# Softmax normalisation moved ahead of the output projection for the last head pair, with both heads accumulated in one PSUM region

A Trainium2 kernel in raw Bass, reviewed for correctness before it was run.

## The reference

~~~python
import numpy as np
import jax
import jax.numpy as jnp
def _softmax(x, axis=-1):
    return jax.nn.softmax(x, axis=axis)
def _gelu(x):
    return jax.nn.gelu(x, approximate=True)
def _silu(x):
    return jax.nn.silu(x)
def _sigmoid(x):
    return jax.nn.sigmoid(x)
def _layernorm(x, axis=-1, eps=1e-05):
    m = jnp.mean(x, axis=axis, keepdims=True)
    v = jnp.var(x, axis=axis, keepdims=True)
    return (x - m) / jnp.sqrt(v + eps)
def _scatter_add(tgt, idx, src, axis=0):
    return tgt.at[idx].add(src)
def _segment_sum(src, seg, n):
    return jax.ops.segment_sum(src, seg, n)
kernel_name = 'mk_seq_preln_d2_jaxref_r8_b4906e'
def setup_inputs(seed: int=0):
    np.random.seed(seed)
    _w = jnp.asarray
    def _L0_attn_setup():
        import jax, jax.numpy as jnp
        import numpy as np
        ROPE_BASE = 10000.0
        ROPE_SCALE = 1.0
        ATTN_SCALE = 0.08838834764831845
        WINDOW = 128
        EPS = 1e-06
        def rms_norm(x, scale):
            var = jnp.mean(jnp.square(x), axis=-1, keepdims=True)
            return x * jax.lax.rsqrt(var + EPS) * scale
        def apply_rope(x, positions):
            H = x.shape[-1]
            frac = jnp.arange(0, H, 2, dtype=jnp.float32) / H
            timescale = ROPE_BASE ** frac
            sinusoid = positions[..., None].astype(jnp.float32) / timescale
            sinusoid = sinusoid / ROPE_SCALE
            sin = jnp.sin(sinusoid)[:, :, None, :]
            cos = jnp.cos(sinusoid)[:, :, None, :]
            x1, x2 = jnp.split(x, 2, axis=-1)
            return jnp.concatenate([x1 * cos - x2 * sin, x2 * cos + x1 * sin], axis=-1).astype(x.dtype)
        key = jax.random.key(seed)
        ks = jax.random.split(key, 4)
        B, T, D, N, K, H = (1, 512, 256, 16, 8, 128)
        return {'x': jax.random.normal(ks[0], (B, T, D), jnp.float32), 'q_kernel': jax.random.normal(ks[1], (N, D, H), jnp.float32) * D ** (-0.5), 'kv_kernel': jax.random.normal(ks[2], (2, K, D, H), jnp.float32) * D ** (-0.5), 'out_kernel': jax.random.normal(ks[3], (N, H, D), jnp.float32) * (N * H) ** (-0.5), 'q_norm_scale': jnp.ones((H,), jnp.float32), 'k_norm_scale': jnp.ones((H,), jnp.float32)}
    _L0_attn_in = _L0_attn_setup()
    def _L0_ffn_setup():
        import jax, jax.numpy as jnp
        import numpy as np
        def _sparsify_2to4(h):
            B, S, I = h.shape
            g = h.reshape(B, S, I // 4, 4)
            a = jnp.abs(g)
            _, idx = jax.lax.top_k(a, 2)
            pos = jnp.arange(4)
            mask = (pos == idx[..., 0:1]) | (pos == idx[..., 1:2])
            return (g * mask.astype(g.dtype)).reshape(B, S, I)
        key = jax.random.key(seed)
        k1, k2, k3, k4 = jax.random.split(key, 4)
        B, S, H, I = (4, 256, 256, 1024)
        x = jax.random.normal(k1, (B, S, H), dtype=jnp.float32)
        w_gate = jax.random.normal(k2, (H, I), dtype=jnp.float32) / np.sqrt(H)
        w_up = jax.random.normal(k3, (H, I), dtype=jnp.float32) / np.sqrt(H)
        w_down = jax.random.normal(k4, (I, H), dtype=jnp.float32) / np.sqrt(I)
        return {'x': x, 'w_gate': w_gate, 'w_up': w_up, 'w_down': w_down}
    _L0_ffn_in = _L0_ffn_setup()
    def _L1_attn_setup():
        import jax, jax.numpy as jnp
        import numpy as np
        key = jax.random.key(seed)
        ks = jax.random.split(key, 5)
        B, S, D = (1, 512, 256)
        H, Dh = (16, 128)
        scale = 1.0 / np.sqrt(D).astype(np.float32)
        return {'x': jax.random.normal(ks[0], (B, S, D), dtype=jnp.float32), 'W_K': jax.random.normal(ks[1], (H, Dh, D), dtype=jnp.float32) * scale, 'W_Q': jax.random.normal(ks[2], (H, Dh, D), dtype=jnp.float32) * scale, 'W_V': jax.random.normal(ks[3], (H, Dh, D), dtype=jnp.float32) * scale, 'W_O': jax.random.normal(ks[4], (D, H * Dh), dtype=jnp.float32) * scale}
    _L1_attn_in = _L1_attn_setup()
    def _L1_ffn_setup():
        import jax, jax.numpy as jnp
        import numpy as np
        B, S, D, H = (4, 256, 256, 1024)
        def fwht(x):
            orig_shape = x.shape
            n = orig_shape[-1]
            x = x.reshape(-1, n)
            h = 1
            while h < n:
                xb = x.reshape(-1, n // (2 * h), 2, h)
                a = xb[:, :, 0, :]
                b = xb[:, :, 1, :]
                x = jnp.stack([a + b, a - b], axis=2).reshape(-1, n)
                h *= 2
            scale = jnp.asarray(1.0 / np.sqrt(n), dtype=x.dtype)
            return (x * scale).reshape(orig_shape)
        key = jax.random.key(seed)
        kx, k1, k2, k3 = jax.random.split(key, 4)
        x = jax.random.normal(kx, (B, S, D), dtype=jnp.float32)
        W1 = jax.random.normal(k1, (H, D), dtype=jnp.float32) * (1.0 / np.sqrt(D))
        W2 = jax.random.normal(k2, (D, H), dtype=jnp.float32) * (1.0 / np.sqrt(H))
        W3 = jax.random.normal(k3, (H, D), dtype=jnp.float32) * (1.0 / np.sqrt(D))
        return {'x': x, 'W1': W1, 'W2': W2, 'W3': W3}
    _L1_ffn_in = _L1_ffn_setup()
    _d = {'L0_attn_x': _L0_attn_in['x'], 'L0_attn_q_kernel': _L0_attn_in['q_kernel'], 'L0_attn_kv_kernel': _L0_attn_in['kv_kernel'], 'L0_attn_out_kernel': _L0_attn_in['out_kernel'], 'L0_attn_q_norm_scale': _L0_attn_in['q_norm_scale'], 'L0_attn_k_norm_scale': _L0_attn_in['k_norm_scale'], 'L0_ffn_w_gate': _L0_ffn_in['w_gate'], 'L0_ffn_w_up': _L0_ffn_in['w_up'], 'L0_ffn_w_down': _L0_ffn_in['w_down'], 'L1_attn_W_K': _L1_attn_in['W_K'], 'L1_attn_W_Q': _L1_attn_in['W_Q'], 'L1_attn_W_V': _L1_attn_in['W_V'], 'L1_attn_W_O': _L1_attn_in['W_O'], 'L1_ffn_W1': _L1_ffn_in['W1'], 'L1_ffn_W2': _L1_ffn_in['W2'], 'L1_ffn_W3': _L1_ffn_in['W3']}
    _x0 = _d['L0_attn_x']
    _d['L0_attn_x'] = jax.random.normal(jax.random.fold_in(jax.random.key(seed), 1), (4, 256, 256), dtype=_x0.dtype)
    del _x0
    return _d
def reference(L0_attn_x, L0_attn_q_kernel, L0_attn_kv_kernel, L0_attn_out_kernel, L0_attn_q_norm_scale, L0_attn_k_norm_scale, L0_ffn_w_gate, L0_ffn_w_up, L0_ffn_w_down, L1_attn_W_K, L1_attn_W_Q, L1_attn_W_V, L1_attn_W_O, L1_ffn_W1, L1_ffn_W2, L1_ffn_W3):
    def _L0_attn_ref(x, q_kernel, kv_kernel, out_kernel, q_norm_scale, k_norm_scale):
        import jax, jax.numpy as jnp
        import numpy as np
        ROPE_BASE = 10000.0
        ROPE_SCALE = 1.0
        ATTN_SCALE = 0.08838834764831845
        WINDOW = 128
        EPS = 1e-06
        def rms_norm(x, scale):
            var = jnp.mean(jnp.square(x), axis=-1, keepdims=True)
            return x * jax.lax.rsqrt(var + EPS) * scale
        def apply_rope(x, positions):
            H = x.shape[-1]
            frac = jnp.arange(0, H, 2, dtype=jnp.float32) / H
            timescale = ROPE_BASE ** frac
            sinusoid = positions[..., None].astype(jnp.float32) / timescale
            sinusoid = sinusoid / ROPE_SCALE
            sin = jnp.sin(sinusoid)[:, :, None, :]
            cos = jnp.cos(sinusoid)[:, :, None, :]
            x1, x2 = jnp.split(x, 2, axis=-1)
            return jnp.concatenate([x1 * cos - x2 * sin, x2 * cos + x1 * sin], axis=-1).astype(x.dtype)
        B, T, D = x.shape
        N, _, H = q_kernel.shape
        K = kv_kernel.shape[1]
        G = N // K
        q = jnp.einsum('btd,ndh->btnh', x, q_kernel)
        kv = jnp.einsum('bsd,ckdh->cbskh', x, kv_kernel)
        k, v = (kv[0], kv[1])
        q = rms_norm(q, q_norm_scale)
        k = rms_norm(k, k_norm_scale)
        positions = jnp.broadcast_to(jnp.arange(T)[None, :], (B, T))
        q = apply_rope(q, positions)
        k = apply_rope(k, positions)
        i = jnp.arange(T)[:, None]
        j = jnp.arange(T)[None, :]
        mask = (j <= i) & (i - j < WINDOW)
        qg = q.reshape(B, T, K, G, H)
        logits = jnp.einsum('btkgh,bskh->bkgts', qg * ATTN_SCALE, k)
        logits = jnp.where(mask[None, None, None], logits, jnp.finfo(logits.dtype).min)
        probs = jax.nn.softmax(logits, axis=-1)
        enc = jnp.einsum('bkgts,bskh->btkgh', probs, v).reshape(B, T, N, H)
        return jnp.einsum('btnh,nhd->btd', enc, out_kernel)
    def _L0_ffn_ref(x, w_gate, w_up, w_down):
        import jax, jax.numpy as jnp
        import numpy as np
        def _sparsify_2to4(h):
            B, S, I = h.shape
            g = h.reshape(B, S, I // 4, 4)
            a = jnp.abs(g)
            _, idx = jax.lax.top_k(a, 2)
            pos = jnp.arange(4)
            mask = (pos == idx[..., 0:1]) | (pos == idx[..., 1:2])
            return (g * mask.astype(g.dtype)).reshape(B, S, I)
        h = jax.nn.silu(jnp.einsum('bsh,hi->bsi', x, w_gate)) * jnp.einsum('bsh,hi->bsi', x, w_up)
        h_sparse = _sparsify_2to4(h)
        return jnp.einsum('bsi,ih->bsh', h_sparse, w_down)
    def _L1_attn_ref(x, W_K, W_Q, W_V, W_O):
        import jax, jax.numpy as jnp
        import numpy as np
        b, pos, d_model = x.shape
        d_head = W_K.shape[1]
        k = jnp.einsum('ihd,bpd->biph', W_K, x)
        q = jnp.einsum('ihd,bpd->biph', W_Q, x)
        v = jnp.einsum('ihd,bpd->biph', W_V, x)
        scores = jnp.einsum('biph,biqh->biqp', k, q)
        mask = jnp.tril(jnp.ones((pos, pos), dtype=x.dtype))
        masked = scores * mask - jnp.float32(10000000000.0) * (1.0 - mask)
        attn = jax.nn.softmax(masked / jnp.sqrt(jnp.float32(d_head)), axis=-1)
        z = jnp.einsum('biqp,biph->biqh', attn, v)
        z_flat = jnp.transpose(z, (0, 2, 1, 3)).reshape(b, pos, -1)
        out = jnp.einsum('df,bqf->bqd', W_O, z_flat)
        return out
    def _L1_ffn_ref(x, W1, W2, W3):
        import jax, jax.numpy as jnp
        import numpy as np
        B, S, D, H = (4, 256, 256, 1024)
        def fwht(x):
            orig_shape = x.shape
            n = orig_shape[-1]
            x = x.reshape(-1, n)
            h = 1
            while h < n:
                xb = x.reshape(-1, n // (2 * h), 2, h)
                a = xb[:, :, 0, :]
                b = xb[:, :, 1, :]
                x = jnp.stack([a + b, a - b], axis=2).reshape(-1, n)
                h *= 2
            scale = jnp.asarray(1.0 / np.sqrt(n), dtype=x.dtype)
            return (x * scale).reshape(orig_shape)
        up_gate = jnp.einsum('bsd,hd->bsh', x, W1)
        up_lin = jnp.einsum('bsd,hd->bsh', x, W3)
        hidden = jax.nn.silu(up_gate) * up_lin
        hidden = fwht(hidden)
        out = jnp.einsum('bsh,dh->bsd', hidden, W2)
        return out
    x = L0_attn_x
    x = x + _L0_attn_ref(_layernorm(x, axis=-1), L0_attn_q_kernel, L0_attn_kv_kernel, L0_attn_out_kernel, L0_attn_q_norm_scale, L0_attn_k_norm_scale)
    x = x + _L0_ffn_ref(_layernorm(x, axis=-1), L0_ffn_w_gate, L0_ffn_w_up, L0_ffn_w_down)
    x = x + _L1_attn_ref(_layernorm(x, axis=-1), L1_attn_W_K, L1_attn_W_Q, L1_attn_W_V, L1_attn_W_O)
    x = x + _L1_ffn_ref(_layernorm(x, axis=-1), L1_ffn_W1, L1_ffn_W2, L1_ffn_W3)
    return x
_drawn_inputs = setup_inputs
def setup_inputs(seed=0):
    import zlib
    import numpy as np
    out = dict(_drawn_inputs(seed))
    spreads = {'L0_attn_q_norm_scale': (1.0, 0.2), 'L0_attn_k_norm_scale': (1.0, 0.2)}
    factors = {}
    for name, (base, spread) in spreads.items():
        noise = np.random.default_rng([zlib.crc32(name.encode()), seed]).standard_normal(out[name].shape)
        drawn = base * np.exp(spread * noise) if base else spread * noise
        out[name] = jnp.asarray(drawn.astype(out[name].dtype))
    for name, factor in factors.items():
        out[name] = (out[name] * factor).astype(out[name].dtype)
    return out
~~~

## The kernel before

This version passed the check below.

Parts that the change does not touch are left out, as marked.

~~~python
from contextlib import ExitStack
import concourse.bass as bass
from concourse import mybir
F32 = mybir.dt.float32
F32R = mybir.dt.float32r
BF16 = mybir.dt.bfloat16
U8, U16 = mybir.dt.uint8, mybir.dt.uint16
ALU = mybir.AluOpType
ACT = mybir.ActivationFunctionType
P = 128
D = 256
NC = D // P
TOK = 1024
TILES = TOK // P
DH = 128
PAIRS = 8
UNITS = 8 * PAIRS
HID = 1024
LN_EPS = 1e-5
RMS_EPS = 1e-6
ATTN_SCALE = 0.08838834764831845
ROPE_BASE = 10000.0
HIGH = 3.0e38
MASKED = -1.0e30
WA = (1024, 1536)
WA_FFN = 2048
WB = 512
WB_FFN = 1024
FIRST_SLOT, LOOP_FROM, LOOP_STEP, LOOPS, LAST_SLOT = -5, 11, 16, 3, 70
FIRST_TAIL = UNITS - 8 + 7
TAIL_SLOT = UNITS - 4
SECOND_OUTPUT_FROM, SECOND_OUTPUT_TQ = UNITS - 10, UNITS - 6
FIRST_SPLIT, SPLIT_VALUES = (8, 0), UNITS - 8
SPLIT_SCORES = 8
FIRST_MEANS = LOOP_FROM + 3
FIRST_B = (0, 1, 2, 4)
WARM_UP = (11, 2, 3)
HI_HI, HI_LO, LO_HI = (0, 0), (0, 1), (1, 0)
PASSES = (HI_HI, HI_LO, LO_HI)
def live(it, c):
    return it is not None or 0 <= c < UNITS
def need(eng, sem, it, c, per=1):
    if it is not None:
        eng.wait_ge(sem, it * (LOOP_STEP * per) + max(c, 1))
    elif c > 0:
        eng.wait_ge(sem, c)
def need_pairs(eng, sem, it, c, per_pair):
    if it is not None:
        eng.wait_ge(sem, it * (2 * per_pair) + c)
    elif c > 0:
        eng.wait_ge(sem, c)
def in_parts(L, it, m):
    return it is not None or FIRST_SPLIT[L] <= m < SPLIT_VALUES
def build(nc, x_in, wa, wax, wb, wdown0, w2t, consts, scales, out):
    with ExitStack() as ctx:
        def sb(name, shape, dt=F32):
            return ctx.enter_context(nc.sbuf_tensor(name, shape, dt))
        def sem(name):
            return ctx.enter_context(nc.semaphore(name))
        bank = [ctx.enter_context(nc.psum_tensor(f"bank{i}", [P, 512], F32)) for i in range(8)]
        S_BANK, PJ_BANK, TQ_BANK, PT_BANK, O_BANK, OP_BANK = 0, 2, 4, 5, 6, 7
# ... lines 62 to 67 left out
        with ExitStack() as whole:
            def sb1(name, shape):
                return whole.enter_context(nc.sbuf_tensor(name, shape, F32))
# ... lines 71 to 87 left out
        qk1 = qk[:, :, :].rearrange("p a t -> p (a t)").rearrange("p (s w x) -> p s w x", s=2, w=4)
        def q_part(part, hh):
            return q_parts[:, 2 * hh + part, :]
        def k_part(part, hh, half):
            return ((k_gate[:, 0, :], k_gate[:, 1, :]), (k_last[:, 0, :], k_last[:, 1, :]),
                    (k_raw0[:, :], k_raw1[:, :]), (k_v[:, 0, :], k_v[:, 1, :]))[2 * hh + part][half]
        v0 = v[:, 0, :, :].rearrange("p t d -> p (t d)").rearrange("p (s t d) -> p s t d", s=2, t=TILES)
        def v_plain(L, slot, t):
            if L == 0:
                return v0[:, slot, t, :]
# ... lines 98 to 128 left out
        with ExitStack() as feed_forward:
            work = feed_forward.enter_context(nc.sbuf_tensor("work", [P, 2560], F32))
# ... lines 131 to 138 left out
        with ExitStack() as first_layer:
            def sb0(name, shape):
                return first_layer.enter_context(nc.sbuf_tensor(name, shape, F32))
# ... lines 142 to 144 left out
            sin_t = sb0("sin_t", [P, 2, 3, DH])
        v_early = sb("v_early", [P, 2, 2, 512], F32R)
        turned = [turned0, sb("turned1", [P, 2, 2, 256], F32R)]
        def v_part(L, part, slot, e):
            if L == 0:
                return b_w[slot][part][:, WB + e * DH:WB + (e + 1) * DH]
            if e < 2:
                return v_early[:, slot, part, e * D:(e + 1) * D]
            return b_w[slot][part][:, WB + (e - 2) * D:WB + (e - 1) * D]
        w2_b = work[:, 0:8 * D].rearrange("p (a d) -> p a d", d=D)
        s_x = [sem(f"x_loaded{i}") for i in range(5)]
        s_ident, s_rope, s_mask = sem("identity_loaded"), sem("rotation_loaded"), sem("masks_loaded")
        s_scl, s_w2 = sem("scales_loaded"), sem("w2_loaded")
        s_zero, s_half, s_scq = (sem(n) for n in ("zero_set", "half_set", "qscale_made"))
        s_sin, s_cos, s_second = (sem(n) for n in ("sin_made", "cos_made", "second_head_tables"))
        ln = {n: sem("ln_" + n) for n in ("stats", "mv", "ve", "r", "xn", "turned", "hi", "lo")}
        names = ("scores", "max", "exp", "rinv", "pt", "ptev", "pv", "ehi", "elo", "op", "opadd0", "opadd",
                 "proj", "vproj", "qkev", "vev", "sq", "ms", "rp", "rot", "radd", "roped", "tq", "tqev",
                 "a0hi", "a0", "ahi", "a", "bhi", "b", "ptlo", "vlo", "qklo", "tqlo")
        at = [{n: sem(f"L{L}_{n}") for n in names} for L in range(2)]
        raw_as = [[sem(f"L{L}_raw_a{s}") for s in range(2)] for L in range(2)]
        raw_bs = [[sem(f"L{L}_raw_b{s}") for s in range(2)] for L in range(2)]
        fnames = ("whi", "w", "gate", "up", "silu", "h", "abs", "cmp", "hs", "hi", "lo", "whi2", "w2", "down", "xadd")
        ff = [{n: sem(f"F{f}_{n}") for n in fnames} for f in range(2)]
        s_late, s_late_hi, s_late_lo = (sem("late_columns_" + n) for n in ("loaded", "high", "low"))
        s_bf, s_hadmm, s_hadev = (sem(n) for n in ("butterfly", "had_product", "w2_made"))
        s_blank = sem("blank_set")
        s_out = sem("stored")
        def ffn_pieces(f):
            rest, main = WA_FFN - WA[f], WA[f]
            late = [[(f"x{s}", s, main + c, c) for c in range(0, rest, 512)] for s in range(2)]
            first = [("a9", 1, c, c) for c in range(0, main, 512)]
            ps = first + late[1] if f == 0 else late[0] + late[1] + first
            if f == 1:
                ps += [(f"b{s}", s, c, c) for s in range(2) for c in (0, 512)]
            return ps
        pieces = [ffn_pieces(f) for f in range(2)]
        POOL_PIECES = 2
# ... lines 183 to 195 left out
        def ln_dve_ve(dve, st, t):
            dve.wait_ge(ln["mv"], 8 * st + t + 1)
            nc.vector.tensor_scalar(ln_ve[:, t:t + 1], ln_mv[:, t, 1:2], LN_EPS, None, ALU.add).then_inc(ln["ve"], 1)
        def ln_dve_stats(dve, st, *tiles):
            for step in (ln_dve_bn, ln_dve_aggr, ln_dve_ve):
# ... lines 201 to 206 left out
        def ln_dve_aggr_two(dve, st, t):
# ... lines 208 to 210 left out
            nc.vector.tensor_scalar(ln_ve[:, t:t + 2].unsqueeze(2), ln_mv[:, t:t + 2, 1:2], LN_EPS, None,
                                    ALU.add).then_inc(ln["ve"], 2)
        def ln_pool_two(pool, st, t):
            pool.wait_ge(ln["ve"], 8 * st + t + 2)
# ... lines 215 to 226 left out
        def ln_pe(pe, st, t, bk):
            i = 8 * st + t
            pe.wait_ge(ln["xn"], i + 1)
            for c in range(NC):
                mm = pe.transpose(bank[bk][:, c * P:(c + 1) * P], xn[:, t % 4, c * P:(c + 1) * P], ident)
            mm.then_inc(ln["turned"], 1)
        def ln_act(act, st, t, bk):
            i = 8 * st + t
# ... lines 235 to 237 left out
        def ln_dve_lo(dve, st, t, bk):
# ... lines 239 to 241 left out
            nc.vector.tensor_tensor(xT[1][:, :, t * P:(t + 1) * P], src, xT[0][:, :, t * P:(t + 1) * P].bitcast(F32),
                                    ALU.subtract).then_inc(ln["lo"], 1)
        def output_bank(m):
            if m < SECOND_OUTPUT_FROM or m % 2:
                return bank[OP_BANK]
            return bank[TQ_BANK if m >= SECOND_OUTPUT_TQ else PJ_BANK]
        def pe_scores(pe, L, it, c):
            s = at[L]
            if live(it, c):
# ... lines 251 to 273 left out
                else:
                    mm = pe.matmul(ps[:, 128:384], qk1[:, 1, q, ts], qk1[:, :, k, ts], start=True, stop=True)
                mm.then_inc(s["scores"], 1)
        def pe_output(pe, L, it, c):
            s = at[L]
            m = c - 6
            if live(it, m):
                t, slot = m % 8, (m // 8) % 2
                need(pe, s["elo"], it, m - t % 2 + 2)
                if t == 0:
                    need_pairs(pe, s["b"], it, 4 * (m // 8 + 1), 4)
                if m == SECOND_OUTPUT_FROM:
                    pe.wait_ge(s["rot" if L == 0 else "qkev"], UNITS - 1)
                    if L == 1:
                        pe.wait_ge(s["qklo"], UNITS - 1 - SPLIT_SCORES)
                    if L == 0:
                        pe.wait_ge(s["vlo"], (UNITS - FIRST_SPLIT[0]) // 2)
                elif m == SECOND_OUTPUT_TQ:
                    pe.wait_ge(s["tqev" if L == 0 else "vev"], UNITS)
                    if L == 1:
                        pe.wait_ge(s["vlo"], UNITS // 2)
                    else:
                        pe.wait_ge(s["tqlo"], UNITS - SPLIT_SCORES)
                elif m > SECOND_OUTPUT_FROM:
                    pe.wait_ge(s["opadd"], m - 1)
                else:
                    need(pe, s["opadd"], it, m)
                for h in range(2):
                    for i, (l, r) in enumerate(PASSES):
                        mm = pe.matmul(output_bank(m)[:, h * D:(h + 1) * D], enc[l][:, h, t * P:(t + 1) * P],
                                       b_w[slot][r][:, h * D:(h + 1) * D], start=i == 0, stop=i == 2)
                mm.then_inc(s["op"], 1)
        def pe_turn_probs(pe, L, it, c):
            s = at[L]
            m = c - 2
            if live(it, m):
                need(pe, s["exp"], it, 2 * m + 2, 2)
                need(pe, s["ptev"], it, m)
                if it is not None or m > FIRST_SPLIT[L]:
                    need(pe, s["ptlo"], it, (m if it is not None else min(m, SPLIT_VALUES)) - FIRST_SPLIT[L])
                for j in range(3):
                    mm = pe.transpose(bank[PT_BANK][:, j * P:(j + 1) * P], probs[:, m % 4, j * P:(j + 1) * P], ident)
                mm.then_inc(s["pt"], 1)
        def pe_values(pe, L, it, c):
            s = at[L]
            m = c - 3
            if live(it, m):
                u = m % 8
                b, hh = u // 2, u % 2
                vc = 0 if L == 0 else hh * DH
                need(pe, s["ptev"], it, m + 1)
                need(pe, s["vev"], it, m - hh + 2)
                need(pe, s["elo"], it, m)
                if in_parts(L, it, m):
                    need(pe, s["ptlo"], it, m + 1 - FIRST_SPLIT[L])
                    need_pairs(pe, s["vlo"], it, (m - hh + 2 - FIRST_SPLIT[L]) // 2, 4)
# ... lines 330 to 337 left out
        def pe_turn_heads(pe, L, it, c):
            s = at[L]
            if L == 0:
                m = c + 3
                if live(it, m):
# ... lines 343 to 346 left out
                    for j in range(3):
                        mm = pe.transpose(bank[TQ_BANK][:, j * P:(j + 1) * P], rot_a[:, m % 2, j * P:(j + 1) * P], ident)
                    mm.then_inc(s["tq"], 1)
        def pe_warm_up(pe, n):
            for _ in range(n):
                pe.matmul(bank[S_BANK][:, :], blank[:, 0:P], blank[:, 0:512], start=True, stop=True)
        def pe_slot(pe, L, it, c):
# ... lines 354 to 364 left out
            if live(it, m):
                t, slot = m % 8, (m // 8) % 2
                if t == 0:
                    if it is None and m == 0:
                        if L == 1:
                            pe.wait_ge(s["a0"], 4)
                    else:
                        need_pairs(pe, s["a"], it, 4 * (m // 8), 4)
# ... lines 373 to 376 left out
                if L == 0:
# ... lines 378 to 383 left out
                    for i, (g, (l, r)) in enumerate(order):
                        if it is None and m < 2 and g == 0:
                            if (l, r) == HI_HI:
                                pe.wait_ge(s["a0hi"], 1)
                            elif (l, r) == HI_LO:
                                if m == 0:
                                    pe_warm_up(pe, WARM_UP[2])
                                pe.wait_ge(s["a0"], 1)
                            pe.wait_ge(ln["lo" if l else "hi"], m + 1)
                        mm = pe.matmul(ps[:, :], xT[l][:, g, t * P:(t + 1) * P], a_w[slot][r][:, g * 512:(g + 1) * 512],
                                       start=i == 0, stop=i == 5)
                else:
# ... lines 396 to 399 left out
                    for i, (g, (l, r)) in enumerate([(g, p) for g in range(NC) for p in PASSES]):
                        mm = pe.matmul(ps[:, :], a_w[slot][l][:, g * 768 + w * P:g * 768 + (w + 1) * P],
                                       xT[r][:, g, half * 512:(half + 1) * 512], start=i == 0, stop=i == 5)
                mm.then_inc(s["proj"], 1)
            if L == 0 and it is None and c in (-2, 0):
                for t in (c + 6, c + 7):
# ... lines 406 to 408 left out
            if L == 1:
                m = c + 5
                if live(it, m):
# ... lines 412 to 416 left out
                    for i, (g, (l, r)) in enumerate([(g, p) for g in range(NC) for p in PASSES]):
                        mm = pe.matmul(bank[TQ_BANK][:, 0:D], xT[l][:, g, t * P:(t + 1) * P],
                                       a_w[slot][r][:, g * 768 + 512:(g + 1) * 768], start=i == 0, stop=i == 5)
                    mm.then_inc(s["vproj"], 1)
            pe_turn_probs(pe, L, it, c)
            pe_values(pe, L, it, c)
# ... lines 423 to 435 left out
        def act_slot(act, L, it, c):
# ... lines 437 to 440 left out
            if live(it, m):
# ... lines 442 to 444 left out
                need(act, s["op"], it, m - hh - 6)
                nc.scalar.copy(enc[0][:, hh, b * D:(b + 1) * D], bank[O_BANK][:, 0:D]).then_inc(s["ehi"], 1)
            m = c + 4
            if live(it, m):
# ... lines 449 to 459 left out
                else:
# ... lines 461 to 466 left out
                    if it is None and m < SPLIT_SCORES:
                        nc.scalar.copy(dst, src).then_inc(s["qkev"], 1)
                    else:
                        nc.scalar.copy(dst[:, 0, :, :], src[:, 0, :, :])
# ... lines 471 to 491 left out
            if L == 0:
                m = c + 2
                if live(it, m):
                    t = m % 8
                    need(act, s["tq"], it, m + 1)
                    need(act, s["scores"], it, m - t % 2 - 6)
                    src = bank[TQ_BANK][:, 0:384].rearrange("p (a t) -> p a t", a=3)
                    ts, odd = slice(t // 2 * P, (t // 2 + 1) * P), t % 2
                    if it is None and m < SPLIT_SCORES:
                        nc.scalar.copy(qk1[:, odd, 0:3, ts], src).then_inc(s["tqev"], 1)
                    else:
                        nc.scalar.copy(k0_parts[:, 0, t * P:(t + 1) * P], src[:, 2, :])
                        if odd:
                            nc.scalar.copy(q_parts[:, 0:2, ts], src[:, 0:2, :]).then_inc(s["tqev"], 1)
                        else:
                            nc.scalar.copy(qk1[:, 0, 0:3, ts], src).then_inc(s["tqev"], 1)
            if L == 0 and it is None and UNITS - 2 <= c < UNITS:
                act_late_hi(act, c - UNITS + 2)
            if c >= TAIL_SLOT:
                act_turned(act, L, it, c - 2)
            if live(it, c):
                need(act, s["pt"], it, c - 3)
                for r, (c0, c1) in enumerate(((0, 128), (128, 384))):
                    need(act, s["max"], it, 2 * c + 1 + r, 2)
                    nc.scalar.activation(probs[:, c % 4, c0:c1], scores[:, c % 2, c0:c1], ACT.Exp,
                                         bias=negmax[:, c % 2, r:r + 1], scale=-1.0,
                                         accum_out=rowsum[:, c % 16, r:r + 1]).then_inc(s["exp"], 1)
        def dve_rinv(dve, L, it, c):
            s, m = at[L], c - 2
            if live(it, m) and m % 2 == 0:
                need(dve, s["exp"], it, 2 * m + 4, 2)
                u = m % 16
                nc.vector.reciprocal(rinv[:, u:u + 2, :], rowsum[:, u:u + 2, :]).then_inc(s["rinv"], 1)
        def dve_residual(dve, L, it, c, hh):
            s, m = at[L], c - 7
            if live(it, m):
                if hh == 0:
                    need(dve, s["op"], it, m + 1)
                    need_pairs(dve, s["rinv"], it, m // 2 + 1, 4)
                else:
                    need(dve, s["opadd0"], it, m + 1)
                u, r = (m - m % 2 + hh) % 16, m % 2
                nc.vector.scalar_tensor_tensor(out=x[:, m % 8, :], in0=output_bank(m)[:, hh * D:(hh + 1) * D],
                                               scalar=rinv[:, u, r:r + 1], in1=x[:, m % 8, :], op0=ALU.mult,
                                               op1=ALU.add).then_inc(s["opadd" if hh else "opadd0"], 1)
        def dve_enc_lo(dve, L, it, c):
            s, m = at[L], c - 4
            if live(it, m):
                w = m % 8
                need(dve, s["ehi"], it, m + 1)
                dst = slice((w // 2) * D, (w // 2 + 1) * D)
                nc.vector.tensor_tensor(enc[1][:, w % 2, dst], bank[O_BANK][:, 0:D], enc[0][:, w % 2, dst].bitcast(F32),
                                        ALU.subtract).then_inc(s["elo"], 1)
        def dve_turned_lo(dve, L, it, m):
            s = at[L]
            if live(it, m) and in_parts(L, it, m):
                need(dve, s["ptev"], it, m + 1)
                nc.vector.tensor_tensor(turned[L][:, 1, m % 2, :], bank[PT_BANK][:, 0:256], turned[L][:, 0, m % 2, :].bitcast(F32),
                                        ALU.subtract).then_inc(s["ptlo"], 1)
        def dve_scores_wait(dve, L, it, c):
            s = at[L]
# ... lines 553 to 566 left out
        def dve_heads_lo(dve, L, it, c):
            s, m = at[L], c + 2
            if L == 0 and (it is not None or SPLIT_SCORES <= m < UNITS):
# ... lines 570 to 575 left out
                nc.vector.tensor_tensor(k0_parts[:, 1, t * P:(t + 1) * P], bank[TQ_BANK][:, 256:384],
                                        k0_parts[:, 0, t * P:(t + 1) * P].bitcast(F32), ALU.subtract).then_inc(s["tqlo"], 1)
        def dve_slot(dve, L, it, c):
            s = at[L]
            if c < TAIL_SLOT:
                dve_residual(dve, L, it, c, 0)
                dve_rinv(dve, L, it, c)
                dve_residual(dve, L, it, c, 1)
                dve_turned_lo(dve, L, it, c - 3)
                dve_scores_wait(dve, L, it, c)
                dve_enc_lo(dve, L, it, c)
                dve_maxima(dve, L, it, c)
                dve_heads_lo(dve, L, it, c)
            else:
                if c < UNITS:
                    dve_residual(dve, L, it, c, 0)
                    dve_enc_lo(dve, L, it, c)
                    dve_heads_lo(dve, L, it, c)
                    dve_residual(dve, L, it, c, 1)
                    dve_scores_wait(dve, L, it, c)
                    dve_maxima(dve, L, it, c)
                    dve_rinv(dve, L, it, c)
                return
            m = c + 4
            if live(it, m):
                t = m % 8
                if L == 1 and (it is not None or m >= SPLIT_SCORES):
                    need(dve, s["qkev"], it, m + 1)
                    half, w = t // 4, t % 4
                    if w % 2 == 0:
                        cs = slice(half * D, (half + 1) * D)
                        parts = [q_part(i, w // 2)[:, cs].rearrange("p (b d) -> p b d", b=2) for i in range(2)]
                        src = bank[PJ_BANK + m % 2][:, :].rearrange("p (b s d) -> p s b d", b=2, s=2)[:, 1, :, :]
                    else:
                        parts = [k_part(i, w // 2, half) for i in range(2)]
                        src = bank[PJ_BANK + m % 2][:, :]
                    nc.vector.tensor_tensor(parts[1], src, parts[0].bitcast(F32), ALU.subtract).then_inc(s["qklo"], 1)
                if L == 1 and t % 2 == 0:
                    need(dve, s["vev"], it, m + 1)
                    nc.vector.tensor_tensor(v_part(1, 1, m // 8 % 2, t // 2), bank[TQ_BANK][:, 0:D],
                                            v_part(1, 0, m // 8 % 2, t // 2).bitcast(F32), ALU.subtract).then_inc(s["vlo"], 1)
                if L == 0:
                    ps = bank[PJ_BANK + m % 2]
# ... lines 619 to 622 left out
                    if it is None and m < FIRST_MEANS:
                        dve.wait_ge(s["sq"], 3 * m + 3)
                        nc.vector.tensor_tensor(meansq[:, m % 2, :], sumsq[:, m % 2, :], rms_eps[:, :], ALU.add).then_inc(s["ms"], 1)
                    need(dve, s["radd"], it, m - 1)
                    nc.vector.tensor_tensor(
# ... lines 628 to 630 left out
                    if t % 2 == 0 and (it is not None or m >= FIRST_SPLIT[0]):
                        nc.vector.tensor_tensor(v_part(0, 1, m // 8 % 2, t // 2), ps[:, 384:512],
                                                v_part(0, 0, m // 8 % 2, t // 2).bitcast(F32), ALU.subtract).then_inc(s["vlo"], 1)
        def split(hi, lo, src, eng, s_hi, wait, s_lo):
            nc.gpsimd.tensor_tensor(hi, src, zero[:, 0:1].broadcast_to(list(src.shape)), ALU.add).then_inc(s_hi, 1)
            wait()
            nc.gpsimd.tensor_tensor(lo, src, hi.bitcast(F32), ALU.subtract).then_inc(s_lo, 1)
        def pool_slot(pool, L, it, c):
            s = at[L]
            if L == 0:
                m = c + 3
                if live(it, m):
                    t = m % 8
                    if it is not None or m >= FIRST_MEANS:
                        need(pool, s["sq"], it, 3 * m + 3, 3)
                        nc.gpsimd.tensor_tensor(meansq[:, m % 2, :], sumsq[:, m % 2, :], rms_eps[:, :], ALU.add).then_inc(s["ms"], 1)
                    need(pool, s["ms"], it, m + 1)
                    need(pool, s["max"], it, 2 * (m - t % 2) - 12, 2)
                    nc.gpsimd.tensor_tensor(rms_r[:, t, :], meansq[:, m % 2, :], neg_half[:, 0:3], ALU.pow).then_inc(s["rp"], 1)
                    need(pool, s["rot"], it, m + 1)
                    nc.gpsimd.tensor_tensor(rot_a[:, m % 2, :], rot_a[:, m % 2, :], rot_b[:, m % 2, :],
                                            ALU.add).then_inc(s["radd"], 1)
                    need(pool, s["radd"], it, m + 1)
                    need(pool, s["rp"], it, m + 1)
# ... lines 655 to 696 left out
        def pe_gate_up(pe, f, k, tiles=range(4)):
# ... lines 698 to 700 left out
            for j in tiles:
# ... lines 702 to 727 left out
                else:
                    pe.wait_ge(L["ptev"], UNITS)
                    pe.wait_ge(ln["lo"], base + 4)
                    if f == 0:
                        pe.wait_ge(L["opadd"], UNITS - 1)
                for up in range(2):
                    ps = bank[2 * r + up]
                    for q, (g, (l, rr)) in enumerate([(g, p) for g in range(NC) for p in PASSES]):
                        c0 = g * HID + up * 512 + j * P
                        mm = pe.matmul(ps[:, :], a_w[t][l][:, c0:c0 + P], xT[rr][:, g, th * 512:(th + 1) * 512],
                                       start=q == 0, stop=q == 5)
                    mm.then_inc(s["up" if up else "gate"], 1)
                turns = (((), (4,), (5,), (6,), (7,)) if f == 0 else ((4,), (5, 6), (7,), ()))
                if i < len(turns):
                    for tile in turns[i]:
                        if tile == 4:
                            pe.wait_ge(L["elo"], UNITS)
                        elif tile == 5:
                            pe.wait_ge(L["opadd"], UNITS)
                        else:
                            pe.wait_ge(ln["lo"], base + tile - 1)
# ... lines 749 to 758 left out
        def pe_drain0(pe):
            L = at[0]
# ... lines 761 to 821 left out
        def pe_last_down1(pe):
# ... lines 823 to 825 left out
            for j in range(4):
                pe.wait_ge(s["hi"], 12 + j + 1)
                pe.wait_ge(s["lo"], 12 + j + 1)
                for tt in range(4):
# ... lines 830 to 833 left out
                    if j == 3:
                        mm.then_inc(s["down"], 1)
        def pe_hadamard(pe, q):
            pe.wait_ge(at[1]["max"], 2 * UNITS)
# ... lines 838 to 968 left out
            ln_dve_lo(dve, st, 4, 6)
            dve_hidden(dve, f, 0)
            ln_dve_lo(dve, st, 5, 7)
            ln_dve_lo(dve, st, 6, 6)
            dve_hidden(dve, f, 1)
            ln_dve_lo(dve, st, 7, 7)
            dve_hidden(dve, f, 2)
            dve_hidden(dve, f, 3)
        def dve_drain0(dve):
            def stats(t):
                dve.wait_ge(at[0]["opadd"], UNITS - 8 + t + 1)
                ln_dve_stats(dve, 1, t)
            def lo(t):
                ln_dve_lo(dve, 1, t, (PJ_BANK if t < 4 else 6) + t % 2)
            def residual(t):
                dve_residual(dve, 0, None, UNITS - 1 + t, 0)
                dve_residual(dve, 0, None, UNITS - 1 + t, 1)
            dve_enc_lo(dve, 0, None, UNITS)
            residual(1)
            ln_dve_scale(dve, 1, 0)
            stats(1)
            dve_rinv(dve, 0, None, UNITS)
            for t in (2, 3):
                dve_enc_lo(dve, 0, None, UNITS - 1 + t)
                dve_residual(dve, 0, None, UNITS - 1 + t, 0)
                lo(t - 2)
                dve_residual(dve, 0, None, UNITS - 1 + t, 1)
                ln_dve_scale(dve, 1, t - 1)
                stats(t)
            dve_enc_lo(dve, 0, None, UNITS + 3)
            lo(2)
            ln_dve_scale(dve, 1, 3)
            residual(4)
            lo(3)
            stats(4)
            residual(5)
            ln_dve_scale(dve, 1, 4)
            stats(5)
            dve_hidden(dve, 0, 0)
            residual(6)
# ... lines 1009 to 1022 left out
        def dve_xadd(dve, f, k, tt):
            s = ff[f]
            d, t = 4 * k + tt, 4 * (k // 2) + tt
            dve.wait_ge(s["down"], d + 1)
            nc.vector.tensor_tensor(x[:, t, :], down_bank(f, d)[:, 0:D], x[:, t, :], ALU.add).then_inc(s["xadd"], 1)
            if f == 0 and k == 1:
                dve.wait_ge(s["xadd"], d + 1)
# ... lines 1030 to 1039 left out
        def dve_count(dve, k, step):
            if step == 0:
                dve.wait_ge(ff[0]["cmp"], 3 * k + 3)
                nc.vector.tensor_scalar(flags2[:, 6:8, :], flags2[:, 4:6, :], -1.0, 257.0, ALU.mult, ALU.add).then_inc(s_sum, 1)
                nc.vector.tensor_tensor(sums2[:, 0:2, :], flags2[:, 0:2, :], flags2[:, 2:4, :], ALU.add).then_inc(s_sum, 1)
                nc.vector.tensor_tensor(sums2[:, 2:4, :], flags2[:, 0:4:2, :], flags2[:, 1:4:2, :], ALU.add).then_inc(s_sum, 1)
            else:
                dve.wait_ge(s_sum, 3 * k + 3)
                nc.vector.tensor_tensor(votes2[:, 0:2, :], sums2[:, 0:2, :], flags2[:, 4:8:2, :], ALU.add).then_inc(s_vote, 1)
                nc.vector.tensor_tensor(votes2[:, 2:4, :], sums2[:, 2:4, :], flags2[:, 7:3:-2, :], ALU.add).then_inc(s_vote, 1)
        def dve_keep(dve, k, half):
            j = 2 * half
# ... lines 1052 to 1063 left out
        def act_next_a(act):
            act.wait_ge(raw_as[1][0], 16)
            act.wait_ge(ff[0]["up"], 12)
            for part in range(4):
                cs = slice(part * A0, (part + 1) * A0)
                nc.scalar.copy(a_w[0][0][:, cs], raw_a[:, 0, cs]).then_inc(at[1]["a0hi"], 1)
        def dve_next_a(dve, *parts):
            for part in parts:
                cs = slice(part * A0, (part + 1) * A0)
                dve.wait_ge(at[1]["a0hi"], part + 1)
                nc.vector.tensor_tensor(a_w[0][1][:, cs], raw_a[:, 0, cs], a_w[0][0][:, cs].bitcast(F32),
                                        ALU.subtract).then_inc(at[1]["a0"], 1)
        def dve_ffn0(dve):
            for k in range(3):
# ... lines 1078 to 1137 left out
        def piece_views(eng, f, n):
            what, slot, col, src = pieces[f][n]
            L = at[f]
# ... lines 1141 to 1219 left out
        def _(sp):
# ... lines 1221 to 1225 left out
            for L in range(2):
                s = at[L]
                def load_a(it, pair):
# ... lines 1229 to 1232 left out
                    if it is None and pair == 2:
                        sp.wait_ge(s["a0"], 1 if L == 0 else 4)
                    else:
                        need_pairs(sp, s["a"], it, 4 * (pair - 2), 4)
                    n = pair if it is None else it * 2 + pair
                    if not (L == 0 and it is None and pair == 0):
                        sp.dma_start(raw_a[:, slot, 0:WA[L]], wa[L][n]).then_inc(raw_as[L][slot], 16)
                def load_b(it, pair):
                    slot = pair % 2
# ... lines 1242 to 1244 left out
                    if it is not None or pair < PAIRS:
                        need_pairs(sp, s["b"], it, 4 * (pair - 1), 4)
                        sp.dma_start(raw_b[:, slot, 0:WB], wb[L][n]).then_inc(raw_bs[L][slot], 16)
                def load(it, pair):
                    load_a(it, pair)
# ... lines 1250 to 1317 left out
        QA = WA[0] // 4
        @block.scalar
        def _(act):
# ... lines 1321 to 1325 left out
            act.wait_ge(raw_as[0][0], 16)
            nc.scalar.copy(a_w[0][0][:, 0:WA[0]], raw_a[:, 0, 0:WA[0]]).then_inc(at[0]["a0hi"], 1)
            for t in range(2):
                ln_act(act, 0, t, 4 + t)
# ... lines 1330 to 1333 left out
            for L in range(2):
                def head(c):
# ... lines 1336 to 1338 left out
                    if L == 0 and -2 <= c < 2:
                        if c == -2:
                            act.wait_ge(raw_as[0][1], 16)
                        cs = slice((c + 2) * QA, (c + 3) * QA)
                        nc.scalar.copy(a_w[1][0][:, cs], raw_a[:, 1, cs]).then_inc(at[0]["ahi"], 1)
                    elif L == 1 and c == -2:
                        for t in (4, 5):
# ... lines 1346 to 1362 left out
        def _(dve):
            nc.vector.memset(probs[:, 0, :], 0.0).then_inc(s_blank, 1)
            for t in range(2):
                dve.wait_ge(s_x[t], 16)
# ... lines 1367 to 1374 left out
            ln_dve_aggr_two(dve, 0, 2)
            dve.wait_ge(at[0]["a0hi"], 1)
            nc.vector.tensor_tensor(a_w[0][1][:, 0:WA[0]], raw_a[:, 0, 0:WA[0]], a_w[0][0][:, 0:WA[0]].bitcast(F32),
                                    ALU.subtract).then_inc(at[0]["a0"], 1)
            ln_dve_lo(dve, 0, 0, 4)
            ln_dve_lo(dve, 0, 1, 5)
            ln_dve_scale(dve, 0, 2)
            ln_dve_scale(dve, 0, 3)
            dve.wait_ge(s_sin, 2)
            dve.wait_ge(s_cos, 2)
            dve.wait_ge(s_second, 2)
            for L in range(2):
                def tail(t):
                    st, c = 2 * L + 1, t + FIRST_TAIL
                    if t < 0:
                        return
                    if t > 0:
                        dve_residual(dve, L, None, c, 0)
                        dve_enc_lo(dve, L, None, c)
                        dve_residual(dve, L, None, c, 1)
                        ln_dve_scale(dve, st, t - 1)
                    dve.wait_ge(at[L]["opadd"], UNITS - 8 + t + 1)
                    ln_dve_bn(dve, st, t)
                    if 2 <= t < 6:
                        ln_dve_lo(dve, st, t - 2, PJ_BANK + t % 2)
                    ln_dve_aggr(dve, st, t)
                    ln_dve_ve(dve, st, t)
                    if t == 1:
                        dve_rinv(dve, L, None, c)
                def head(c):
                    if L == 0 and c == -4:
                        for t in (2, 3):
                            ln_dve_lo(dve, 0, t, 4 + t)
                        dve.wait_ge(s_x[3], 16)
                        ln_dve_stats_two(dve, 0, 4)
                    elif L == 0 and c == -3:
                        ln_dve_scale(dve, 0, 4)
                        ln_dve_scale(dve, 0, 5)
                    elif L == 0 and c == -2:
                        ln_dve_lo(dve, 0, 4, 6)
                        ln_dve_lo(dve, 0, 5, 7)
                        dve.wait_ge(s_x[4], 16)
                        ln_dve_stats_two(dve, 0, 6)
                    elif L == 0 and c == -1:
                        ln_dve_scale(dve, 0, 6)
                        ln_dve_scale(dve, 0, 7)
                    elif L == 0 and c == 0:
# ... lines 1422 to 1425 left out
                    if L == 0 and -1 <= c < 3:
                        cs = slice((c + 1) * QA, (c + 2) * QA)
                        dve.wait_ge(at[0]["ahi"], c + 2)
                        nc.vector.tensor_tensor(a_w[1][1][:, cs], raw_a[:, 1, cs], a_w[1][0][:, cs].bitcast(F32),
                                                ALU.subtract).then_inc(at[0]["a"], 1)
# ... lines 1431 to 1450 left out
        def _(pe):
# ... lines 1452 to 1457 left out
            for L in range(2):
# ... lines 1459 to 1478 left out
                def tail(t):
                    if L == 1 and 1 <= t < 5:
                        pe_hadamard(pe, t - 1)
                    if 1 <= t < 5:
                        if t == 1:
                            pe.wait_ge(at[L]["rot" if L == 0 else "qkev"], UNITS)
                            if L == 1:
                                pe.wait_ge(at[L]["qklo"], UNITS - SPLIT_SCORES)
                            pe.wait_ge(at[L]["opadd"], SECOND_OUTPUT_TQ - 1)
                        elif t >= 3:
                            pe.wait_ge(ln["lo"], 8 * (2 * L + 1) + t - 2)
# ... lines 1490 to 1513 left out
def kernel(**inputs):
# ... lines 1515 to 1545 left out
    d = {n: nc.dram_tensor(f"in_{n}", v.shape, F32, kind="ExternalInput").ap() for n, v in arrays.items()}
    out = nc.dram_tensor("out", (TOK, D), F32, kind="ExternalOutput").ap()
# ... lines 1548 to 1552 left out
~~~

## The change

For the last eight units of each attention layer, the probabilities are multiplied by the reciprocal row sums on ScalarE before PE transposes them. The two heads of an output tile can then accumulate in one PSUM group. The residual update shrinks from two chained multiply-adds to a single add, which shortens the tail before the next layer norm. Two new semaphores, `unitsum` and `normal`, order the reciprocal, the scaling and the transpose.

~~~diff
--- before.py
+++ after.py
@@ -31,8 +31,9 @@
 TAIL_SLOT = UNITS - 4
 SECOND_OUTPUT_FROM, SECOND_OUTPUT_TQ = UNITS - 10, UNITS - 6
 FIRST_SPLIT, SPLIT_VALUES = (8, 0), UNITS - 8
 SPLIT_SCORES = 8
+NORMAL_FROM = UNITS - 8
 FIRST_MEANS = LOOP_FROM + 3
 FIRST_B = (0, 1, 2, 4)
 WARM_UP = (11, 2, 3)
 HI_HI, HI_LO, LO_HI = (0, 0), (0, 1), (1, 0)
@@ -159,9 +160,9 @@
         s_sin, s_cos, s_second = (sem(n) for n in ("sin_made", "cos_made", "second_head_tables"))
         ln = {n: sem("ln_" + n) for n in ("stats", "mv", "ve", "r", "xn", "turned", "hi", "lo")}
         names = ("scores", "max", "exp", "rinv", "pt", "ptev", "pv", "ehi", "elo", "op", "opadd0", "opadd",
                  "proj", "vproj", "qkev", "vev", "sq", "ms", "rp", "rot", "radd", "roped", "tq", "tqev",
-                 "a0hi", "a0", "ahi", "a", "bhi", "b", "ptlo", "vlo", "qklo", "tqlo")
+                 "a0hi", "a0", "ahi", "a", "bhi", "b", "ptlo", "vlo", "normal", "unitsum", "qklo", "tqlo")
         at = [{n: sem(f"L{L}_{n}") for n in names} for L in range(2)]
         raw_as = [[sem(f"L{L}_raw_a{s}") for s in range(2)] for L in range(2)]
         raw_bs = [[sem(f"L{L}_raw_b{s}") for s in range(2)] for L in range(2)]
         fnames = ("whi", "w", "gate", "up", "silu", "h", "abs", "cmp", "hs", "hi", "lo", "whi2", "w2", "down", "xadd")
@@ -297,18 +298,22 @@
                 elif m > SECOND_OUTPUT_FROM:
                     pe.wait_ge(s["opadd"], m - 1)
                 else:
                     need(pe, s["opadd"], it, m)
+                both = it is None and m >= NORMAL_FROM
                 for h in range(2):
+                    dst = output_bank(m)[:, 0:D] if both else output_bank(m)[:, h * D:(h + 1) * D]
                     for i, (l, r) in enumerate(PASSES):
-                        mm = pe.matmul(output_bank(m)[:, h * D:(h + 1) * D], enc[l][:, h, t * P:(t + 1) * P],
-                                       b_w[slot][r][:, h * D:(h + 1) * D], start=i == 0, stop=i == 2)
+                        mm = pe.matmul(dst, enc[l][:, h, t * P:(t + 1) * P], b_w[slot][r][:, h * D:(h + 1) * D],
+                                       start=i == 0 and not (both and h), stop=i == 2 and (h == 1 or not both))
                 mm.then_inc(s["op"], 1)
         def pe_turn_probs(pe, L, it, c):
             s = at[L]
             m = c - 2
             if live(it, m):
                 need(pe, s["exp"], it, 2 * m + 2, 2)
+                if it is None and m >= NORMAL_FROM:
+                    pe.wait_ge(s["normal"], 2 * (m - NORMAL_FROM) + 2)
                 need(pe, s["ptev"], it, m)
                 if it is not None or m > FIRST_SPLIT[L]:
                     need(pe, s["ptlo"], it, (m if it is not None else min(m, SPLIT_VALUES)) - FIRST_SPLIT[L])
                 for j in range(3):
@@ -506,8 +511,13 @@
                         else:
                             nc.scalar.copy(qk1[:, 0, 0:3, ts], src).then_inc(s["tqev"], 1)
             if L == 0 and it is None and UNITS - 2 <= c < UNITS:
                 act_late_hi(act, c - UNITS + 2)
+            if it is None and NORMAL_FROM < c <= UNITS:
+                u = c - 1
+                act.wait_ge(s["unitsum"], u - NORMAL_FROM + 1)
+                for r, (c0, c1) in enumerate(((0, 128), (128, 384))):
+                    nc.scalar.mul(probs[:, u % 4, c0:c1], probs[:, u % 4, c0:c1], rinv[:, u % 16, r:r + 1]).then_inc(s["normal"], 1)
             if c >= TAIL_SLOT:
                 act_turned(act, L, it, c - 2)
             if live(it, c):
                 need(act, s["pt"], it, c - 3)
@@ -517,15 +527,23 @@
                                          bias=negmax[:, c % 2, r:r + 1], scale=-1.0,
                                          accum_out=rowsum[:, c % 16, r:r + 1]).then_inc(s["exp"], 1)
         def dve_rinv(dve, L, it, c):
             s, m = at[L], c - 2
-            if live(it, m) and m % 2 == 0:
+            if it is None and NORMAL_FROM < c <= UNITS:
+                u = c - 1
+                dve.wait_ge(s["exp"], 2 * u + 2)
+                nc.vector.reciprocal(rinv[:, u % 16, :], rowsum[:, u % 16, :]).then_inc(s["unitsum"], 1)
+            if live(it, m) and m % 2 == 0 and (it is not None or m < NORMAL_FROM):
                 need(dve, s["exp"], it, 2 * m + 4, 2)
                 u = m % 16
                 nc.vector.reciprocal(rinv[:, u:u + 2, :], rowsum[:, u:u + 2, :]).then_inc(s["rinv"], 1)
         def dve_residual(dve, L, it, c, hh):
             s, m = at[L], c - 7
-            if live(it, m):
+            if it is None and m >= NORMAL_FROM:
+                if hh == 0 and m < UNITS:
+                    dve.wait_ge(s["op"], m + 1)
+                    nc.vector.tensor_tensor(x[:, m % 8, :], output_bank(m)[:, 0:D], x[:, m % 8, :], ALU.add).then_inc(s["opadd"], 1)
+            elif live(it, m):
                 if hh == 0:
                     need(dve, s["op"], it, m + 1)
                     need_pairs(dve, s["rinv"], it, m // 2 + 1, 4)
                 else:
@@ -590,12 +608,12 @@
                 if c < UNITS:
                     dve_residual(dve, L, it, c, 0)
                     dve_enc_lo(dve, L, it, c)
                     dve_heads_lo(dve, L, it, c)
+                    dve_rinv(dve, L, it, c)
                     dve_residual(dve, L, it, c, 1)
                     dve_scores_wait(dve, L, it, c)
                     dve_maxima(dve, L, it, c)
-                    dve_rinv(dve, L, it, c)
                 return
             m = c + 4
             if live(it, m):
                 t = m % 8
@@ -983,12 +1001,12 @@
             def residual(t):
                 dve_residual(dve, 0, None, UNITS - 1 + t, 0)
                 dve_residual(dve, 0, None, UNITS - 1 + t, 1)
             dve_enc_lo(dve, 0, None, UNITS)
+            dve_rinv(dve, 0, None, UNITS)
             residual(1)
             ln_dve_scale(dve, 1, 0)
             stats(1)
-            dve_rinv(dve, 0, None, UNITS)
             for t in (2, 3):
                 dve_enc_lo(dve, 0, None, UNITS - 1 + t)
                 dve_residual(dve, 0, None, UNITS - 1 + t, 0)
                 lo(t - 2)
@@ -1390,18 +1408,17 @@
                         return
                     if t > 0:
                         dve_residual(dve, L, None, c, 0)
                         dve_enc_lo(dve, L, None, c)
+                        dve_rinv(dve, L, None, c)
                         dve_residual(dve, L, None, c, 1)
                         ln_dve_scale(dve, st, t - 1)
                     dve.wait_ge(at[L]["opadd"], UNITS - 8 + t + 1)
                     ln_dve_bn(dve, st, t)
                     if 2 <= t < 6:
                         ln_dve_lo(dve, st, t - 2, PJ_BANK + t % 2)
                     ln_dve_aggr(dve, st, t)
                     ln_dve_ve(dve, st, t)
-                    if t == 1:
-                        dve_rinv(dve, L, None, c)
                 def head(c):
                     if L == 0 and c == -4:
                         for t in (2, 3):
                             ln_dve_lo(dve, 0, t, 4 + t)
~~~

## The check

The check is the build for the chip, then a run in the instruction-level simulator with its race detector on. The run must end, and the outputs must be finite and agree with the reference within bounds. The ways it can end:

A. it passes
B. a data race: two accesses to the same memory (SBUF, PSUM or DRAM) that nothing orders, a PSUM bank conflict among them
C. a semaphore race: a wait that different increments can meet, or an increment or clear that is not ordered with a wait and can change what the wait sees
D. deadlock or hang: instructions wait on each other for ever, whether the build finds the cycle, the simulator stops, or the run times out
E. NaN or inf turns up in an output or on the way
F. wrong values: finite, but they differ from the reference by more than the check allows
G. a read of memory that was never written or still holds another tile's data, or an access out of bounds
H. the build refuses the kernel: no space, an operand or instruction that the hardware rules do not allow, or a check of the builder such as low-precision accumulation
I. the chip stops the program with an error

## The review, before the run

**Which slots run with `it is None`.** The constants are `FIRST_SLOT, LOOP_FROM, LOOP_STEP, LOOPS, LAST_SLOT = -5, 11, 16, 3, 70`. The head covers slots -5..10. Three trips of sixteen cover 11..58, and the written-out tail covers 59..70. Existing limits agree with this: value parts run at `m = c - 3`, so `FIRST_SPLIT[0] = 8` is slot 11 and `SPLIT_VALUES = 56` is slot 59. The loop driver itself is in the omitted lines.

**`unitsum` (DVE to ACT).** The increment sits under `if it is None and NORMAL_FROM < c <= UNITS`, with `u = c - 1`. The range on paper is c = 57..64, units 56..63. Slots 57 and 58 belong to the last loop trip, where `it` is not None and the template c is 25 and 26. Only c = 59..64 (units 58..63) reach the increment, which gives six in all.

ACT has the same guard, but its wait counts from unit 56: `act.wait_ge(s["unitsum"], u - NORMAL_FROM + 1)`. Its first wait, at c = 59, is for 58 - 56 + 1 = 3. Its last, at c = 64, is for 8. The total can never exceed 6.

**Who can move at slot 59.**
- DVE at 59 raises `unitsum` to 1.
- ACT at 59 needs 3, so DVE would have to pass its reciprocals at 60 and 61.
- At 60 DVE runs `dve_residual` and then `dve_enc_lo` before `dve_rinv`. For m = 56 the latter waits for `ehi` at 57.
- The visible pattern has ACT make that copy in its own slot 60, behind the wait at 59.
- PE at 59 turns m = 57 and waits `pe.wait_ge(s["normal"], 2 * (m - NORMAL_FROM) + 2)`, which is 4. ACT has made 0.

Even with generous reordering, `normal` can reach at most 12, and PE wants 16 for unit 63. The counts alone rule out completion, and this already happens in layer 0.

**Values behind that.** Unit 56 is transposed at c = 58 inside the loop, with no `normal` wait and no scaling. Unit 57 never gets its scaling either. Yet `dve_residual` for m = 56 and 57 takes the new branch and adds the bank without `rinv`. Repairing the counts alone would leave output tiles 0 and 1 wrong for the last head pair.

**`rinv` and `rowsum`.** The loop still makes the paired reciprocal for units 56 and 57 at c = 58, which brings `rinv` to 29. The remaining old residuals, m = 52..55, need at most 28. The new reciprocal for unit 58 writes slot 10, last used for unit 42, and waits for `exp` at 118. Safe.

**`probs`, scaled in place.** ACT would scale after `unitsum`, which implies both `exp` increments of that unit. PE would read after `normal`. The buffer index `u % 4` is not rewritten before `pt`. The order is sound where the counts can be met.

**Output bank.** With `both`, only head 0's first matmul has `start` and only head 1's last has `stop`. All six go to the same columns, so this is one clean accumulation group. The Trainium skill (PSUM — Partial Sum Buffer) says that a matmul without the first flag adds where the written bit is set, which is what head 1 needs.

**`opadd`.** The new branch makes one increment per tile, on `hh == 0` only, and the second call does nothing. Totals still reach 64. `opadd0` stops at 56, and only the old branch waits for it.

**Build rules.** Shapes are `[P, 2]` for the reciprocal, `[P, 256]` for the add and a `[P, 1]` multiplier for `nc.scalar.mul`. Four more semaphores leave the visible total under the 256 on the core, of which some are reserved. PSUM use does not grow.

**Least trust:** the guard `it is None and NORMAL_FROM < c <= UNITS` in `act_slot` and `dve_rinv`, set against a loop that ends at slot 58. The remaining doubt is whether an omitted line writes out the last loop trip with `it` None. In that case the counts would match and the change would look sound.

A 6%, B 2%, C 1%, D 85%, E 0.5%, F 3%, G 0.5%, H 1.5%, I 0.5%

Forecast: D

## The result

The version deadlocked.

~~~text
DeadlockException: Deadlock detected!
simulate(): machine quiescent with 13 timeline(s) still parked — deadlock:
  core 0 I-127: parked on SemWait { wait: SyncWait { sync_type: semaphore, id: 205, ant_name: Some("F0_w"), wait_mode: sem_ge_imm, wait_value: Some(2), wait_reg: None }, receive_overhead_ns: 0 }
  core 0 I-1781: parked on SemWait { wait: SyncWait { sync_type: semaphore, id: 157, ant_name: Some("L0_unitsum"), wait_mode: sem_ge_imm, wait_value: Some(3), wait_reg: None }, receive_overhead_ns: 8 }
  core 0 I-1782: parked on DeviceAcquire { device: Engine { engine: Activation, component: WAIT_STAGE }, role: OTHER, parts: DeviceParts { mask: 65535, mode: 0 } }
  core 0 I-1784: parked on DeviceAcquire { device: Engine { engine: Activation, component: WAIT_STAGE }, role: OTHER, parts: DeviceParts { mask: 65535, mode: 0 } }
  core 0 I-3671: parked on SemWait { wait: SyncWait { sync_type: semaphore, id: 131, ant_name: Some("L0_ehi"), wait_mode: sem_ge_imm, wait_value: Some(57), wait_reg: None }, receive_overhead_ns: 7 }
  core 0 I-3673: parked on DeviceAcquire { device: Engine { engine: DVE, component: WAIT_STAGE }, role: OTHER, parts: DeviceParts { mask: 65535, mode: 0 } }
  core 0 I-3675: parked on DeviceAcquire { device: Engine { engine: DVE, component: WAIT_STAGE }, role: OTHER, parts: DeviceParts { mask: 65535, mode: 0 } }
  core 0 I-3677: parked on DeviceAcquire { device: Engine { engine: DVE, component: WAIT_STAGE }, role: OTHER, parts: DeviceParts { mask: 65535, mode: 0 } }
  core 0 I-3680: parked on DeviceAcquire { device: Engine { engine: DVE, component: WAIT_STAGE }, role: OTHER, parts: DeviceParts { mask: 65535, mode: 0 } }
  core 0 I-6188: parked on SemWait { wait: SyncWait { sync_type: semaphore, id: 156, ant_name: Some("L0_normal"), wait_mode: sem_ge_imm, wait_value: Some(4), wait_reg: None }, receive_overhead_ns: 12 }
  core 0 I-727: parked on SemWait { wait: SyncWait { sync_type: semaphore, id: 235, ant_name: Some("late_columns_high"), wait_mode: sem_ge_imm, wait_value: Some(1), wait_reg: None }, receive_overhead_ns: 35 }
  core 0 I-729: parked on DeviceAcquire { device: Engine { engine: Pool, component: WAIT_STAGE }, role: OTHER, parts: DeviceParts { mask: 65535, mode: 0 } }
  core 0 I-731: parked on DeviceAcquire { device: Engine { engine: Pool, component: WAIT_STAGE }, role: OTHER, parts: DeviceParts { mask: 65535, mode: 0 } }
  Core 0: ACT waits for DVE, DVE waits for ACT.
  The program has branches, so an instruction said to be still to come may never run.
[cut]
~~~

## The repair

A later version passed the same check. Against the failing version:

~~~diff
--- before.py
+++ after.py
@@ -26,19 +26,19 @@
 WA_FFN = 2048
 WB = 512
 WB_FFN = 1024
 FIRST_SLOT, LOOP_FROM, LOOP_STEP, LOOPS, LAST_SLOT = -5, 11, 16, 3, 70
 FIRST_TAIL = UNITS - 8 + 7
 TAIL_SLOT = UNITS - 4
 SECOND_OUTPUT_FROM, SECOND_OUTPUT_TQ = UNITS - 10, UNITS - 6
 FIRST_SPLIT, SPLIT_VALUES = (8, 0), UNITS - 8
 SPLIT_SCORES = 8
-NORMAL_FROM = UNITS - 8
+NORMAL_FROM = UNITS - 6
 FIRST_MEANS = LOOP_FROM + 3
 FIRST_B = (0, 1, 2, 4)
 WARM_UP = (11, 2, 3)
 HI_HI, HI_LO, LO_HI = (0, 0), (0, 1), (1, 0)
 PASSES = (HI_HI, HI_LO, LO_HI)
 def live(it, c):
     return it is not None or 0 <= c < UNITS
 def need(eng, sem, it, c, per=1):
     if it is not None:
~~~

## Why

**The fault.** `NORMAL_FROM = UNITS - 8` is 56, but the code that counts from it runs only in written-out slots. From `FIRST_SLOT, LOOP_FROM, LOOP_STEP, LOOPS, LAST_SLOT = -5, 11, 16, 3, 70`, the three loop trips cover slots 11 to 58. The first written-out slot after them is 59.

Both new pieces sit under `if it is None and NORMAL_FROM < c <= UNITS` with `u = c - 1`. At 56 that names c = 57 to 64, units 56 to 63. Slots 57 and 58 are loop slots, where `it` is not None, so both pieces run only for c = 59 to 64, units 58 to 63.

The waits still count from 56. On ACT, `act.wait_ge(s["unitsum"], u - NORMAL_FROM + 1)` asks at slot 59 for 58 - 56 + 1 = 3. On PE, `pe.wait_ge(s["normal"], 2 * (m - NORMAL_FROM) + 2)` asks at slot 59, with m = 57, for 4. These are the values in the message: `L0_unitsum` 3 and `L0_normal` 4.

**Order of events, layer 0.**
- DVE at slot 59 runs `dve_rinv` for unit 58, the first increment of `unitsum`.
- ACT at slot 59 parks on `unitsum` >= 3. In code order this wait stands before the slot's Exp activations for unit 59.
- DVE at slot 60 takes the `TAIL_SLOT` branch. There `dve_enc_lo`, with m = 56, waits for `ehi` >= 57 and stands before `dve_rinv`, which would make the second increment. This is the parked `L0_ehi` 57.
- The copy that raises `ehi` to 57 is an ACT instruction. The line setting its slot is left out, but the tool's "ACT waits for DVE, DVE waits for ACT" places it behind ACT's parked wait.
- PE at slot 59 parks on `normal` >= 4. ACT's scaling, the only source of increments, is behind ACT's wait. `pe_values` for m = 56 follows `pe_turn_probs` in `pe_slot`, so it has not run either.

No ordering of these instructions could finish. `unitsum` can reach 6 in all against a last wait of 8. `normal` can reach 12, against 16 for unit 63. Moving `dve_rinv` ahead of `dve_enc_lo` at slot 60 would not help: it waits for `exp` >= 120, and unit 59's Exp activations are behind ACT's wait.

**The repair.** Its single line, `NORMAL_FROM = UNITS - 6`, is 58. The guard becomes 58 < c <= 64, which names only the written-out slots 59 to 64. The `unitsum` waits become 1 to 6 against 6 increments. PE waits on `normal` from m = 58, at slot 60, for 2 to 12 against 12.

The same constant selects the arithmetic. Outputs 56 and 57 return to two PSUM groups and to the residual that multiplies by `rinv`. Their reciprocals come from the loop's pair at slot 58, which brings `rinv` to 29, the value `m // 2 + 1` asks for. Outputs 58 to 63 use units 58 to 63, all of which are scaled.

So this is a cure. It also removes a value fault that the deadlock hid: units 56 and 57 were never scaled, yet their residual skipped `rinv`. Renumbering the waits alone would have left that fault (not run). The moved `dve_rinv` calls, the merged matmul group and the new semaphores stay as they were.

**Not settled.** The loop driver is left out, so the slot split is read from the constants and agrees with the parked values and the repair. The message, as far as it is printed here, does not give the value `unitsum` had reached. The parked `F0_w` and `late_columns_high` waits look like consequences, but their code is not fully shown.

## On a chip

Yes, it would hang on a chip: the waits ask for more increments than the program makes, so ACT, DVE and PE would stand still until the execute timed out. This rests on the counts in the code and on the Trainium skill (Debugging Trainium Hangs), which lists unsatisfiable semaphore waits as a cause of hangs; no chip run is shown.

## The review in hindsight

The review was right in its choice and in its cause. The deciding step set the guard's range on paper, "c = 57..64, units 56..63", against the slots the loop owns, and concluded "Only c = 59..64 (units 58..63) reach the increment, which gives six in all". Counting the waits from 56 then gave 3 as ACT's first wait and 4 as PE's, and following DVE's order at slot 60 gave `ehi` at 57 as its stopping point. All three are in the tool's message.

It went past the first stall and showed by totals, 6 against 8 and 12 against 16, that no timing could save the run. It also found that units 56 and 57 would go unscaled behind the deadlock, which the repair's choice of 58 fits.

The totals suffice by themselves. The account of the first stall leaned on a slot inferred from omitted lines, "The visible pattern has ACT make that copy in its own slot 60"; the Exp activations for unit 59, behind ACT's own wait, show that the second increment could not have come whatever DVE's order.

## What to carry to other kernels

When a special case is written only for unrolled slots, work out the first slot that is really outside the loop and check that the constant naming the special case does not make it begin earlier. Count increments over the slots that run and compare them with the first and the last wait, since a wait computed from the same constant may count slots the loop swallowed. Check as well that every place that uses the constant, producer, waiter and arithmetic alike, covers the same set of units.
